# A change to a kernel

A Trainium2 kernel in raw Bass. Each change is traced through the code before it is run; then its result is given, and at the end why.

## The inputs

From the reference program:

~~~python
kernel_name = 'mk_prb_d4_jaxref_r8_f3f353'
~~~

The reference program's inputs, by name, type and shape:

~~~text
L0_attn_x: float32 [4, 256, 512]
L0_attn_wq: float32 [512, 512]
L0_attn_wk: float32 [512, 512]
L0_attn_wv: float32 [512, 512]
L0_attn_wo: float32 [512, 512]
L0_ffn_gate_qweight: int32 [64, 1376]
L0_ffn_gate_scales: float16 [4, 1376]
L0_ffn_gate_zeros: int32 [4, 172]
L0_ffn_up_qweight: int32 [64, 1376]
L0_ffn_up_scales: float16 [4, 1376]
L0_ffn_up_zeros: int32 [4, 172]
L0_ffn_down_qweight: int32 [172, 512]
L0_ffn_down_scales: float16 [11, 512]
L0_ffn_down_zeros: int32 [11, 64]
L1_attn_bv_q: float32 [4, 128]
L1_attn_bv_k: float32 [4, 128]
L1_attn_bv_v: float32 [4, 128]
L1_ffn_W: float32 [512, 512]
L1_ffn_b: float32 [512]
L1_ffn_A: float32 [64, 512]
L1_ffn_B: float32 [512, 64]
L1_ffn_gate_w: float32 [4, 512]
L1_ffn_gate_b: float32 [4]
L2_attn_Wqkv: float32 [6144, 512]
L2_attn_Wo: float32 [512, 4096]
L2_ffn_W_base: float32 [512, 512]
L2_ffn_b_base: float32 [512]
L2_ffn_A_w: float32 [16, 512]
L2_ffn_B_w: float32 [512, 16]
L2_ffn_router_w: float32 [8, 512]
L2_ffn_cores: float32 [8, 16, 16]
L3_attn_Wq: float32 [4096, 512]
L3_attn_bq: float32 [4096]
L3_attn_Wk: float32 [1024, 512]
L3_attn_bk: float32 [1024]
L3_attn_Wv: float32 [1024, 512]
L3_attn_bv: float32 [1024]
L3_attn_Wo: float32 [512, 4096]
L3_attn_M: float32 [8, 128, 128]
L3_attn_z: float32 [8, 128]
L3_ffn_weight_packed: int32 [131072]
L3_ffn_scale: float32 [512, 1]
L3_ffn_zero_point: float32 [512, 1]
L3_ffn_bias: float32 [512]
~~~

## The kernel

This version passes the check below. Parts that the changes do not touch are left out, as marked.

~~~python
def build_program(nc, d, out):
    from contextlib import ExitStack
    import concourse.bass as bass
    from concourse import mybir
    F32, F32R = mybir.dt.float32, mybir.dt.float32r
    BF16, F16, I32 = mybir.dt.bfloat16, mybir.dt.float16, mybir.dt.int32
    ACT, ALU, AXIS = mybir.ActivationFunctionType, mybir.AluOpType, mybir.AxisListType
    P = 128
    C = 512
    KT = C // P
    TOK = 1024
    TT = TOK // P
    SEQ = 256
    NB = TOK // SEQ
# ... lines 15 to 30 left out
    with ctx:
# ... lines 32 to 42 left out
        mask_row = keep("mask_row", [P, 2 * P], BF16)
        mask_ts = mask_row[:, P:2 * P]
# ... lines 45 to 49 left out
        PS = ctx.enter_context(nc.psum_tensor("PS", [P, 8, C], F32))
# ... lines 51 to 54 left out
        def sb(stack, name, shape, dt=F32):
            return stack.enter_context(nc.sbuf_tensor(name, list(shape), dt))
# ... lines 57 to 60 left out
        XNB, TB = 4, 3
# ... lines 62 to 145 left out
        with phase() as late:
# ... lines 147 to 158 left out
            with phase() as st:
# ... lines 160 to 166 left out
                    BwT = sb(st2, "BwT", [R2, C])
                    b2 = sb(st2, "b2", [P, C])
                    axr = sb(st2, "axr", [P, TT, R2 + E2])
                    e_m = sb(st2, "e_m", [P, TT])
                    e_p = sb(st2, "e_p", [P, TT, E2])
                    e_s = sb(st2, "e_s", [P, TT])
                    U2 = sb(st2, "U2", [P, TT, E2, R2])
                    UH = sb(st2, "UH", [P, TOK], F32R)
                    UL = sb(st2, "UL", [P, TOK], F32R)
                    GH = sb(st2, "GH", [P, C], F32R)
                    GL = sb(st2, "GL", [P, C], F32R)
                wo3 = sb(st, "wo3", [P, 4, C])
# ... lines 179 to 186 stand in the diff
                E_p = sb(st, "E_p", [P, 12, P])
                PH = sb(st, "PH", [P, 3, C], F32R)
                PL = sb(st, "PL", [P, 3, C], F32R)
                OH = [sb(st, f"OH{p}", [P, 2, C], F32R) for p in range(2)]
                OL = [sb(st, f"OL{p}", [P, 2, C], F32R) for p in range(2)]
                E_nb = sb(st, "E_nb", [P, 8])
                E_sum = sb(st, "E_sum", [P, 8])
                E_rec = sb(st, "E_rec", [P, 8])
                pk3 = wo3[:, 0:2, :].bitcast(I32)
                zp3, sc3 = wo3[:, 2, :], wo3[:, 3, :]
                q3 = sb(st, "q3", [P, C], I32)
                t3 = [t[:, 2 * u:2 * u + 2, :].rearrange("p n t -> p (n t)") for t in (E_T, E_sw) for u in range(2)]
# ... lines 199 to 238 left out
        def sems(prefix, names):
            return {n: sem(f"{prefix}_{n}") for n in names.split()}
        a = sems("a", "table init proj t1 t2 q hi lo tp ev vps vcp sc least exp rec pt pe pd pv inv rt r ot wo_ps x")
        def prepared(b, g, ago=0):
            v = g + 5 - ago
            at = b + v // G0
            if isinstance(at, int) and at >= NB:
                return None
            return b * G0 + v, at, v % G0 // 4, v % 2, v % 4 // 2
# ... lines 248 to 250 left out
        def quarter(b, g):
            at = {3: 0, 4: 1, 5: 2, 6: 3} if b == NB - 1 else {3: 0, 4: 1, 7: 2}
            if b >= 1 and g in at:
                return b - 1, at[g]
            if b >= 2 and g == 0:
                return b - 2, 3
            return None
        def before(b, g, made):
            return sum(1 for n in range(b * G0 + g) if made(n // G0, n % G0))
        def values_before(b, g):
            return 2 + before(b, g, lambda m, n: n in VALUES and prepared(m, n))
        def quarters_before(b, g):
            return before(b, g, quarter)
        FIRST = range(3, G0)
        def order(h):
            return (h % 2) * 2 + h // 2
# ... lines 267 to 273 stand in the diff
        block = ctx.enter_context(nc.Block())
        def after(eng, signal, n):
            if not isinstance(n, int) or n > 0:
                eng.wait_ge(signal, n)
        def finish(eng, n):
            eng.drain().then_inc(phase_done, 1)
            eng.wait_ge(phase_done, 4 * (n - 1))
        def product3(o, sh, sl, mh, ml, first, last, **shared):
            nc.tensor.matmul(o, sl, mh, start=first, stop=False, **shared)
            nc.tensor.matmul(o, sh, ml, start=False, stop=False, **shared)
            return nc.tensor.matmul(o, sh, mh, start=False, stop=last, **shared)
        @block.sync
        def _(sp):
# ... lines 287 to 296 left out
            for t, name in [(identb, "identb"), (mask01, "mask01"), (mask_row, "mask_row"), (shift_k, "shift_k"), (rope2c, "rope2c"), (rope2s, "rope2s")]:
                sp.dma_start(t[tuple(slice(None) for _ in t.shape)], d[name]).then_inc(late_in, 16)
# ... lines 299 to 309 left out
            def load_tile(n, p):
# ... lines 311 to 314 left out
                sp.dma_start(zb[p][:, :, :], d["z1_scratch"][bass.ds(n, 1), :].rearrange("a (c n) -> a c n", c=3).broadcast_to([P, 3, C]))\
                  .then_inc(f[f"in{p}"], 16)
                sp.dma_start(scb[p][:, :, :], d["scales"][bass.ds(n, 1), :].rearrange("a (c n) -> a c n", c=3).broadcast_to([P, 3, C]))\
# ... lines 318 to 327 left out
            def load_whole(t, name, signal):
                sp.dma_start(t[tuple(slice(None) for _ in t.shape)], d[name]).then_inc(signal, 16)
# ... lines 330 to 366 left out
        def _(pool):
# ... lines 368 to 382 left out
            def rotate(unit):
                U = unit[0]
                pool.wait_ge(a["t1"], U + 1)
                pool.wait_ge(a["t2"], U + 1)
                after(pool, a["lo"], U)
                nc.gpsimd.tensor_tensor(A_q[:, :, :], A_T1[:, :, :], A_sw[:, :, :], ALU.add).then_inc(a["q"], 1)
            def stack_rests(unit):
                U, _, _, _, is_k = unit
                pool.wait_ge(a["hi"], U + 1)
                at = D0 if is_k else 2 * D0
                nc.gpsimd.tensor_tensor(STK[:, :, at:at + D0], A_q[:, :, :], STK[:, :, 0:D0], ALU.subtract).then_inc(a["lo"], 1)
# ... lines 394 to 416 left out
            for tt in range(TT):
                pool.wait_ge(f["acc"], (NF - 2) * TT + tt + 1)
                nc.gpsimd.tensor_tensor(X[:, tt, :], X[:, tt, :], F_half[:, tt, :], ALU.add).then_inc(f["x"], 1)
# ... lines 420 to 422 left out
            for tt in range(TT):
# ... lines 424 to 427 left out
                span = slice(tt * P, (tt + 1) * P)
                nc.gpsimd.tensor_tensor(K1[:, :, span], XT1[:, :, span], qk1[:, :].unsqueeze(2).broadcast_to([P, KT, P]), ALU.mult)\
                  .then_inc(c1["k1"], 1)
            for tt in range(TT):
                pool.wait_ge(ffn_x, tt + 1)
                nc.gpsimd.tensor_tensor(X[:, tt, :], X[:, tt, :], b1[:, :], ALU.add).then_inc(bias_in, 1)
# ... lines 434 to 441 left out
            for tt in range(TT):
                pool.wait_ge(ffn_x, TT + tt + 1)
                nc.gpsimd.tensor_tensor(X[:, tt, :], X[:, tt, :], b2[:, :], ALU.add).then_inc(bias_in, 1)
            finish(pool, 5)
            def l2_sines(i, n):
                heads = (slice(0, 4), slice(4, 5))[n]
                pool.wait_ge(e2["sw"], i * 2 + (n + 1))
                nc.gpsimd.tensor_tensor(E_sw[:, heads, :], E_sw[:, heads, :],
                                        rope2s[:, :].unsqueeze(1).broadcast_to([P, heads.stop - heads.start, SEQ]), ALU.mult)\
                  .then_inc(e2["t2"], 1)
# ... lines 452 to 463 left out
            def sum_wo(h):
                pool.wait_ge(g3["woin"], h * 64 + 64)
                after(pool, g3["wsl"], h)
                nc.gpsimd.tensor_tensor(wo3[:, 0, :], wo3[:, 0, :], wo3[:, 1, :], ALU.add).then_inc(g3["s12"], 1)
                nc.gpsimd.tensor_tensor(wo3[:, 2, :], wo3[:, 2, :], wo3[:, 3, :], ALU.add).then_inc(g3["s12"], 1)
                pool.wait_ge(g3["s12"], h * 2 + 2)
                nc.gpsimd.tensor_tensor(G_wo[:, :], wo3[:, 0, :], wo3[:, 2, :], ALU.add).then_inc(g3["s"], 1)
                pool.wait_ge(g3["wsh"], h + 1)
                at = bass.ds(h, 1)
                nc.gpsimd.tensor_tensor(WSL[:, at, :].rearrange("p a n -> p (a n)"), G_wo[:, :],
                                        f32(WSH[:, at, :]).rearrange("p a n -> p (a n)"), ALU.subtract).then_inc(g3["wsl"], 1)
# ... lines 475 to 492 left out
            for tt in range(TT):
                pool.wait_ge(ffn_x, 2 * TT + tt + 1)
                nc.gpsimd.tensor_tensor(X[:, tt, :], X[:, tt, :], b3[:, :], ALU.add).then_inc(bias_in, 1)
# ... lines 496 to 498 left out
        def _(act):
# ... lines 500 to 509 left out
            def normalise(l, XT=None, each=None, first=None, later=None):
# ... lines 511 to 515 left out
                for tt in range(TT):
                    ln_wait(act, l, "tp", tt + 1)
                    bank = PS[:, tt % TB, :].rearrange("p (k t) -> p k t", k=KT)
# ... lines 519 to 523 left out
            for t, name in [(ident, "ident"), (rope0c, "rope0c"), (rope0s, "rope0s")]:
                act.dma_start(t[tuple(slice(None) for _ in t.shape)], d[name]).then_inc(const_in, 16)
# ... lines 526 to 554 left out
            def take_first(t):
                act.wait_ge(a["pt"], t * 2 - 1)
# ... lines 557 to 562 left out
            def exponentials(t, tb):
                e = t % 2
                act.wait_ge(a["least"], t * 2 + (tb + 1))
# ... lines 566 to 568 left out
                for h in range(4):
                    n, at = order(h), (h // 2) * SEQ
# ... lines 571 to 574 left out
                ins.then_inc(a["exp"], 1)
# ... lines 576 to 638 left out
            for t, name in [(bv, "bv"), (bvr, "bvr"), (AG1, "ag1"), (BT1, "bt1"), (b1, "b1"), (gb1, "gb1")]:
                act.dma_start(t[tuple(slice(None) for _ in t.shape)], d[name]).then_inc(small_in, 16)
# ... lines 641 to 651 left out
            for b in range(NB):
# ... lines 653 to 658 left out
                act.wait_ge(c1["pv"], 2 * b)
# ... lines 660 to 679 left out
            def l2_slot(g, j, step, one, two, first_heads=None, next_heads=None, more_heads=None, between=None):
                i, q = g * NB + j, 1 - j % 2
                if step:
                    act.wait_ge(e2["pq"], i + 1)
# ... lines 684 to 687 left out
                if one:
                    for tb in range(2):
                        act.wait_ge(e2["least"], i * 2 + (tb - 1))
                        if two:
                            act.wait_ge(e2["pt"], i * 2 + (tb - 3))
                        for h in range(4):
                            at = (h % 2) * SEQ
# ... lines 695 to 698 left out
                        last.then_inc(e2["exp"], 1)
                if step:
                    act.wait_ge(e2["pk"], i + 1)
# ... lines 702 to 707 left out
                if one:
                    for tb, n in ((0, slice(0, 1)), (1, slice(1, 3))):
                        act.wait_ge(e2["pt"], i * 2 + (tb - 1))
                        if two:
                            act.wait_ge(e2["pv"], i * 2 + (tb - 3))
                        copy(PH[:, n, :], PS[:, 3 + n.start:3 + n.stop, :], e2["phi"])
                if step:
                    for n, heads in enumerate((slice(0, 4), slice(4, 5))):
                        act.wait_ge(e2["q"], i * 2 + (n + 1))
                        after(act, e2["sc"], i * 2)
                        nc.scalar.activation(QKH[:, heads, :], E_T[:, heads, :], ACT.Copy, scale=1.0 - 2.0 * n).then_inc(e2["qhi"], 1)
# ... lines 719 to 722 left out
                if step:
                    act.wait_ge(e2["vtp"], i + 1)
                    after(act, e2["pv"], i * 2)
                    copy(VH[:, :, :], PS[:, 2, SEQ:2 * SEQ].rearrange("p (s d) -> p s d", s=2), e2["vhi"])
                if one:
                    for tb in range(2):
                        act.wait_ge(e2["pv"], i * 2 + (tb - 1))
                        if not isinstance(i, int) or i >= 3:
                            act.wait_ge(e2["wo"], i * 2 + (tb - 5))
# ... lines 732 to 734 left out
            def l2_group(g, first, more):
# ... lines 736 to 742 left out
                def wo_heads():
                    if not first:
                        act.wait_ge(e2["wo"], g * 8)
# ... lines 746 to 790 left out
        def _(dve):
# ... lines 792 to 794 left out
            def normalise(l, used=None, between={}):
# ... lines 796 to 800 left out
                V.tensor_scalar(B["var"][:, :], B["mv"][:, :, 1], 1e-5, 0.25, ALU.add, ALU.mult).then_inc(ln["var"], 1)
# ... lines 802 to 806 left out
                V.tensor_tensor(B["tmp"][:, :], B["tmp"][:, :], B["sd"][:, :], ALU.add).then_inc(ln["c"], 1)
# ... lines 808 to 829 left out
            def add_dense(l, tt):
                n = (l - 1) * TT + tt
                dve.wait_ge(ffn_ps, n + 1)
                V.tensor_tensor(X[:, tt, :], X[:, tt, :], PS[:, 4 + tt % 3, :], ALU.add).then_inc(ffn_x, 1)
# ... lines 834 to 838 left out
            def scales0(part, first, last):
# ... lines 840 to 844 left out
                V.tensor_scalar(B["var"][:, span], B["mv"][:, span, 1], 1e-5, 0.25, ALU.add, ALU.mult).then_inc(ln["var"], 1)
# ... lines 846 to 850 left out
                V.tensor_tensor(B["tmp"][:, span], B["tmp"][:, span], B["sd"][:, span], ALU.add).then_inc(ln["c"], 1)
# ... lines 852 to 870 left out
            def zeros_plus_one(c):
# ... lines 872 to 875 left out
                V.tensor_tensor(zq[0:NF, :].rearrange("p (w e) -> p w e", e=8),
                                zw[:, c * C // 8:(c + 1) * C // 8].unsqueeze(2).broadcast_to([NF, C // 8, 8]),
                                zshift[:, :].unsqueeze(1).broadcast_to([NF, C // 8, 8]), ALU.logical_shift_right).then_inc(f["z"], 1)
# ... lines 879 to 881 left out
                V.tensor_scalar(z1[:, c * C:(c + 1) * C], zq[0:NF, :], 1, None, ALU.add).then_inc(f["z"], 1)
# ... lines 883 to 902 left out
            def turn_heads(unit, bank=5):
# ... lines 904 to 911 left out
                ins.then_inc(a["t2"], 1)
                V.tensor_tensor(A_T1[:, :, :], ps, rope0c[:, is_k, tl, :].unsqueeze(1).broadcast_to([P, H0 // 2, D0]), ALU.mult).then_inc(a["t1"], 1)
            def stack_heads(unit):
# ... lines 915 to 919 left out
                at = 2 * D0 if is_k else D0
                both = STK[:, :, 0:at + D0].rearrange("p h (n d) -> p h n d", d=D0)[:, :, 0:at // D0 + 1:at // D0, :]
                V.tensor_copy(both.bitcast(F32R), A_q[:, :, :].unsqueeze(2).broadcast_to([P, H0 // 2, 2, D0])).then_inc(a["hi"], 1)
            def take_second(t):
                dve.wait_ge(a["pt"], t * 2)
                after(dve, a["pv"], t - 1)
                V.tensor_copy(A_pT[:, 4:12, :], PS[:, 6:8, :].rearrange("p n (h t) -> p (n h) t", h=4)).then_inc(a["pd"], 1)
            def take_values(unit, n, bank=5, side=1):
                _, b, half, tl, _ = unit
                dve.wait_ge(a["vps"], n)
                if b >= 1:
                    dve.wait_ge(a["pv"], b * G0 + (4 * half - 4))
# ... lines 932 to 935 left out
            def add_quarter(b, q, n):
                dve.wait_ge(a["wo_ps"], n)
                xt = X[:, b * 2 + q // 2, (q % 2) * HALF:(q % 2 + 1) * HALF]
                V.tensor_tensor(xt, xt, PS[:, 5, HALF:2 * HALF], ALU.add).then_inc(a["x"], 1)
            def add_branch(b, tl):
                dve.wait_ge(a["wo_ps"], quarters_before(NB, 0) + (tl + 1))
                V.tensor_tensor(X[:, b * 2 + tl, :], X[:, b * 2 + tl, :], PS[:, 3 - tl, :], ALU.add).then_inc(a["x"], 1)
            def take_outputs(t):
                n = t // 2 - 1
                out = OT0s[n // KT % 2][:, n % KT, :]
                dve.wait_ge(a["pv"], t)
                dve.wait_ge(a["r"], n + 1)
                V.tensor_tensor(out, out, PS[:, 4, 0:SEQ], ALU.mult).then_inc(a["ot"], 1)
            def least(t, tb):
                dve.wait_ge(a["sc"], t * 2 + (tb + 1))
                V.tensor_reduce(A_nb[:, 4 * tb:4 * tb + 4],
                                PS[:, 2 * tb:2 * tb + 2, :].rearrange("p n (h s) -> p (n h) s", h=2)[:, :, 0:(tb + 1) * P],
                                AXIS.X, ALU.min).then_inc(a["least"], 1)
            def invert_sums(t):
                n = t // 2 + 1
                dve.wait_ge(a["exp"], t * 2 + 2)
# ... lines 957 to 959 left out
                V.tensor_copy(A_rec[:, :, :, :, :], A_inv[:, :, :, :].unsqueeze(4).broadcast_to([P, 2, 4, 2, D0])).then_inc(a["rec"], 1)
# ... lines 961 to 1034 left out
            def value_bindings():
                chain(V.scalar_tensor_tensor(vrow[:, :, :], bvr[:, :, :], -1.0, bvr[:, :, :], ALU.mult, ALU.max), c1["c"])
                chain(V.tensor_reduce(vr_al[:, :], vrow[:, :, :], AXIS.X, ALU.add), c1["c"])
                chain(V.tensor_scalar(vr_al[:, :], vr_al[:, :], 1.0 / P, None, ALU.mult), c1["c"])
                chain(V.tensor_scalar(vr_sg[:, :, :], bvr[:, :, :], 0.0, 2.0, ALU.is_ge, ALU.mult), c1["c"])
                chain(V.tensor_scalar(vr_sg[:, :, :], vr_sg[:, :, :], -1.0, None, ALU.add), c1["c"])
                chain(V.tensor_tensor(vr_sg[:, :, :], vr_sg[:, :, :], vr_al[:, :].unsqueeze(2).broadcast_to([P, 4, P]), ALU.mult), c1["c"])
                chain(V.tensor_tensor(vr_sg[:, :, :], vr_sg[:, :, :], bvr[:, :, :], ALU.subtract), c1["c"])
                chain(V.tensor_tensor(vrow[:, :, :], vr_sg[:, :, :], bvr[:, :, :], ALU.add), c1["c"])
            def key_bindings():
                chain(V.tensor_scalar(bv_sg[:, :], bv[:, :], 0.0, 2.0, ALU.is_ge, ALU.mult), c1["c"])
                dve.wait_ge(c1["al"], 1)
                chain(V.scalar_tensor_tensor(bv_sg[:, :], bv_sg[:, :], -1.0, PS[:, 0, 0:12], ALU.add, ALU.mult), c1["c"])
                chain(V.tensor_tensor(bv_sg[:, :], bv_sg[:, :], bv[:, :], ALU.subtract), c1["c"])
                chain(V.tensor_tensor(bv_q[:, :], bv_sg[:, :], bv[:, :], ALU.add), c1["c"])
# ... lines 1050 to 1061 left out
            def accumulate(n):
                for tt in range(TT):
# ... lines 1064 to 1067 left out
                    else:
                        V.tensor_tensor(F_acc[:, tt, :], F_acc[:, tt, :], share, ALU.add).then_inc(f["acc"], 1)
# ... lines 1070 to 1088 left out
            for tt in range(TT + 2):
                if tt < TT:
                    n = (NF - 2) * TT + tt + 1
                    dve.wait_ge(f["dps"], n)
                    V.tensor_tensor(F_half[:, tt, :], F_acc[:, tt, :], PS[:, 4 + tt % 4, :], ALU.add).then_inc(f["acc"], 1)
# ... lines 1094 to 1105 left out
            chain(V.tensor_tensor(gs, gs, gb1[:, :].unsqueeze(1).broadcast_to([P, TT, E1]), ALU.add), c1["gate"])
            chain(V.tensor_reduce(g_m[:, :], gs, AXIS.X, ALU.max), c1["gate"])
            chain(V.tensor_tensor(g_ne[:, :, :], gs, g_m[:, :].unsqueeze(2).broadcast_to([P, TT, E1]), ALU.is_lt), c1["gate"])
            for k in range(3):
# ... lines 1110 to 1112 left out
                chain(V.tensor_tensor(LA[:, :, r:2 * r], LA[:, :, r:2 * r],
                                      g_ne[:, :, k].unsqueeze(2).broadcast_to([P, TT, r]), ALU.mult), c1["gate"])
            gates = count[0]
            assert gates == 9
            for b in range(NB):
# ... lines 1118 to 1120 left out
                seen = mask01[:, :].unsqueeze(1).broadcast_to([P, 4, P])
                V.tensor_tensor(w0, w0, seen, ALU.mult)
                V.tensor_tensor(w1, w1, seen, ALU.mult).then_inc(c1["mask"], 1)
                for tb in range(2):
                    tt = 2 * b + tb
                    dve.wait_ge(c1["pv"], tt + 1)
                    dve.wait_ge(bias_in, tt + 1)
                    V.tensor_tensor(X[:, tt, :], X[:, tt, :], PS[:, 6 + tb, :], ALU.add).then_inc(c1["xa"], 1)
# ... lines 1129 to 1132 left out
            def route():
# ... lines 1134 to 1137 left out
                chain(V.tensor_tensor(e_p[:, :, :], axr[:, :, R2:R2 + E2], e_m[:, :].unsqueeze(2).broadcast_to([P, TT, E2]),
                                      ALU.subtract), d2["c"])
                dve.wait_ge(d2["ax"], 1)
                chain(V.tensor_reduce(e_s[:, :], e_p[:, :, :], AXIS.X, ALU.add), d2["c"])
                chain(V.reciprocal(e_s[:, :], e_s[:, :]), d2["c"])
                chain(V.tensor_tensor(e_p[:, :, :], e_p[:, :, :], e_s[:, :].unsqueeze(2).broadcast_to([P, TT, E2]), ALU.mult), d2["c"])
                for tt in range(TT):
                    last = V.tensor_tensor(U2[:, tt, :, :], e_p[:, tt, :].unsqueeze(2).broadcast_to([P, E2, R2]),
                                           axr[:, tt, 0:R2].unsqueeze(1).broadcast_to([P, E2, R2]), ALU.mult)
# ... lines 1147 to 1155 left out
            for tt in range(TT):
                dve.wait_ge(d2["up"], tt + 1)
                dve.wait_ge(bias_in, TT + tt + 1)
                V.tensor_tensor(X[:, tt, :], X[:, tt, :], PS[:, 2 + tt % 4, :], ALU.add).then_inc(d2["x"], 1)
            finish(dve, 5)
            def scales3(part):
                B, span = ln3_small, slice(part * TP, (part + 1) * TP)
# ... lines 1163 to 1166 left out
                V.tensor_scalar(B["var"][:, span], B["mv"][:, span, 1], 1e-5, 0.25, ALU.add, ALU.mult).then_inc(ln["var"], 1)
            def inverses3(part):
                B, span = ln3_small, slice(part * TP, (part + 1) * TP)
# ... lines 1170 to 1174 left out
                V.tensor_tensor(B["tmp"][:, span], B["tmp"][:, span], B["sd"][:, span], ALU.add).then_inc(ln["c"], 1)
# ... lines 1176 to 1178 left out
            def scale_rows3(tt):
# ... lines 1180 to 1182 left out
                elif tt == 0:
                    dve.wait_ge(e2["pk"], KV2 * NB)
                V.tensor_scalar(xn3[:, tt % XNB, :], X[:, tt, :], B["mv"][:, tt, 0:1], B["rstd"][:, tt:tt + 1], ALU.subtract, ALU.mult)\
                 .then_inc(ln["xn"], 1)
            def row_rests3(tt):
                ln_wait(dve, 3, "hi", tt + 1)
                span = slice(tt * P, (tt + 1) * P)
# ... lines 1190 to 1192 left out
                dve.wait_ge(small_in, SMALL_F3)
                for k in units:
                    if k:
                        dve.wait_ge(f["t"], 3 * NF + k)
                    V.tensor_scalar(q3[:, :], pk3[:, k // 2, :], 4 * (k % 2), 15, ALU.logical_shift_right, ALU.bitwise_and)\
                     .then_inc(f["q"], 1)
                    dve.wait_ge(f["q"], 3 * NF + k + 1)
                    V.tensor_tensor(t3[k], q3[:, :], zp3, ALU.subtract).then_inc(f["t"], 1)
            def int4_rests():
                for k in range(KT):
                    dve.wait_ge(f["hi"], 3 * NF + k + 1)
                    V.tensor_tensor(W3L[:, k, :], t3[k], f32(W3H[:, k, :]), ALU.subtract).then_inc(f["lo"], 1)
# ... lines 1205 to 1216 stand in the diff
                    dve.wait_ge(e2["exp"], i * 2 + (tb - 1))
                    V.reciprocal(E_rec[:, 4 * tb:4 * tb + 4], E_sum[:, 4 * tb:4 * tb + 4]).then_inc(e2["rec"], 1)
                    dve.wait_ge(e2["rec"], i * 2 + (tb - 1))
                    for h in range(4):
                        blocks = slice(h, h + 1) if tb == 0 else slice(4 + 2 * h, 6 + 2 * h)
                        last = V.tensor_scalar(E_p[:, blocks, :], E_p[:, blocks, :], E_rec[:, 4 * tb + h:4 * tb + h + 1], None, ALU.mult)
                    last.then_inc(e2["pn"], 1)
                def cosines(n, heads):
                    if n == 0:
                        dve.wait_ge(e2["sw"], i * 2 + 1)
                        after(dve, e2["qhi"], i * 2)
                    else:
                        dve.wait_ge(e2["vt"], i + 1)
                    V.tensor_tensor(E_T[:, heads, :], PS[:, 0:3, :].rearrange("p n (h t) -> p (n h) t", h=2)[:, heads, :],
                                    rope2c[:, :].unsqueeze(1).broadcast_to([P, heads.stop - heads.start, SEQ]), ALU.mult)\
                     .then_inc(e2["t1"], 1)
                def rotated(n, heads):
                    dve.wait_ge(e2["t1"], i * 2 + (n + 1))
                    dve.wait_ge(e2["t2"], i * 2 + (n + 1))
                    V.tensor_tensor(E_T[:, heads, :], E_T[:, heads, :], E_sw[:, heads, :], ALU.add).then_inc(e2["q"], 1)
                def rotated_rests(n, heads):
                    dve.wait_ge(e2["qhi"], i * 2 + (n + 1))
                    V.scalar_tensor_tensor(QKL[:, heads, :], E_T[:, heads, :], 1.0 - 2.0 * n, f32(QKH[:, heads, :]), ALU.mult, ALU.subtract)\
                     .then_inc(e2["qlo"], 1)
                def add_branch(tb):
                    dve.wait_ge(e2["wo"], i * 2 + (tb - 3))
                    tt = 2 * ((j - 2) % NB) + tb
                    V.tensor_tensor(X[:, tt, :], X[:, tt, :], PS[:, 7 - tb, :], ALU.add).then_inc(e2["x"], 1)
                Q, K = (0, slice(0, 4)), (1, slice(4, 5))
# ... lines 1246 to 1260 left out
                if one:
                    for tb, n in ((0, slice(0, 1)), (1, slice(1, 3))):
                        dve.wait_ge(e2["phi"], i * 2 + (tb - 1))
                        V.tensor_tensor(PL[:, n, :], PS[:, 3 + n.start:3 + n.stop, :], f32(PH[:, n, :]), ALU.subtract)\
                         .then_inc(e2["plo"], 1)
# ... lines 1266 to 1275 left out
                if step:
                    dve.wait_ge(e2["vhi"], i + 1)
                    V.tensor_tensor(VL[:, :, :], PS[:, 2, SEQ:2 * SEQ].rearrange("p (s d) -> p s d", s=2), f32(VH[:, :, :]),
                                    ALU.subtract).then_inc(e2["vlo"], 1)
                if one:
                    for tb in range(2):
                        dve.wait_ge(e2["ohi"], i * 2 + (tb - 1))
                        V.tensor_tensor(OL[q][:, tb, :], PS[:, 3 + tb, :], f32(OH[q][:, tb, :]), ALU.subtract).then_inc(e2["olo"], 1)
# ... lines 1284 to 1327 left out
            def recall(b, heads):
                for h in heads:
                    n = b * H3 + h
                    if turns(n, 0):
                        dve.wait_ge(g3["qps"], n + 1)
                        after(dve, g3["e"], n)
                        V.tensor_scalar(G_m[:, :], PS[:, h % 2, 0:SEQ], bq3[:, h:h + 1], 0.0, ALU.add, ALU.min).then_inc(g3["m"], 1)
# ... lines 1335 to 1337 left out
                    if turns(n, 0):
# ... lines 1339 to 1341 left out
                        V.tensor_tensor(G_s[h % 2][:, :], G_e[:, :], G_r[:, :], ALU.add).then_inc(g3["sum"], 1)
                    if turns(n, 1):
                        dve.wait_ge(g3["nps"], n)
                        o = PS[:, 3 - h % 2, 0:2 * (P + 1)].rearrange("p (t e) -> p t e", t=2)
                        V.tensor_scalar(G_rec[:, :], o[:, :, P], 1e-6, None, ALU.add).then_inc(g3["rc"], 1)
# ... lines 1347 to 1350 left out
                        V.tensor_tensor(G_o[1 - h % 2][:, :, :], o[:, :, 0:P], G_rec[:, :].unsqueeze(2).broadcast_to([P, 2, P]), ALU.mult)\
                         .then_inc(g3["mul"], 1)
                    if h == 2 and turns(n, H3):
                        dve.wait_ge(g3["wo"], b * H3)
                        for tl in range(2):
                            xt = X[:, bass.ds(b * 2 + (tl - 2), 1), :].rearrange("p a c -> p (a c)")
                            V.tensor_tensor(xt, xt, PS[:, 6 + tl, :], ALU.add).then_inc(g3["xo"], 1)
# ... lines 1358 to 1363 left out
        def _(pe):
            mm = nc.tensor.matmul
            def normalise(l, pairs=False, dense=None, ahead=2, early=None):
                xn = LN[l]["xn"]
                for tt in range(TT + ahead):
                    if tt < TT:
# ... lines 1370 to 1372 left out
                        for k in range(KT):
                            src = xn[:, tt % XNB, k * P:(k + 1) * P]
                            if pairs:
                                at = (k // 2) * 2 * P + k % 2
                                src = xn[:, tt % XNB, at:at + 2 * P - 1:2]
# ... lines 1378 to 1385 left out
            def dense_tile(l, tt, WH, WL):
# ... lines 1387 to 1389 left out
                span = slice(tt * P, (tt + 1) * P)
# ... lines 1391 to 1440 left out
            def weighted_values(t, g, pairs):
# ... lines 1442 to 1446 left out
                for s in range(2):
                    for c in range(4):
# ... lines 1449 to 1453 left out
                        else:
                            last = mm(PS[rows32, 4, P:SEQ], stationary, A_pT[:, 8 + h, :], start=False, stop=(e == 1),
                                      skip_group_check=True, tile_position=(0, 32 * c))
                last.then_inc(a["pv"], 1)
            def sums(t):
                pe.wait_ge(a["rec"], t // 2)
# ... lines 1460 to 1477 left out
            def probabilities(t, g, unit, stacks):
# ... lines 1479 to 1481 left out
                pe.wait_ge(a["exp"], t * 2)
                for tb in range(2):
                    if tb == 0 and unit:
                        pe.wait_ge(a["t1"], unit[0] + 1)
                        pe.wait_ge(a["t2"], unit[0] + 1)
# ... lines 1487 to 1492 left out
                    last.then_inc(a["pt"], 1)
            def scores(t, tb):
# ... lines 1495 to 1497 left out
                if t:
                    pe.wait_ge(a["exp"], t * 2 + (tb - 1))
                elif tb:
                    pe.wait_ge(a["t1"], 4)
                    pe.wait_ge(a["t2"], 4)
                for e in range(2):
                    seen = PS[:, 2 * tb + e, :].rearrange("p (h s) -> p h s", h=2)[:, :, tb * P:(tb + 1) * P]
                    mm(seen, identb[:, :], mask_ts.unsqueeze(1).broadcast_to([P, 2, P]), start=True, stop=False, skip_group_check=True)
                for h in range(4):
                    r, n = rows(g, h)
                    at, bank = (h // 2) * SEQ, 2 * tb + h % 2
                    last = mm(PS[:, bank, at:at + (tb + 1) * P], qT[r, n, tb * P:(tb + 1) * P], kT[r, n, 0:(tb + 1) * P], start=False,
                              stop=(h >= 2), skip_group_check=True)
                last.then_inc(a["sc"], 1)
            def attend(b):
                for g in range(G0):
# ... lines 1514 to 1527 left out
                    if unit and (g in VALUES or piece):
                        pe.wait_ge(a["t1"], unit[0] + 1)
                        pe.wait_ge(a["t2"], unit[0] + 1)
# ... lines 1531 to 1565 left out
            pe.wait_ge(a["exp"], 2 * NB * G0)
# ... lines 1567 to 1580 left out
            def down(n, p, first=False):
                pe.wait_ge(f["lo"], n * 3 + 3)
                pe.wait_ge(f["il"], n * 2 + 2)
                for tt in range(TT):
                    if not first or tt >= 4:
                        pe.wait_ge(f["acc"], n * 8 + (tt - 3))
                    span = slice(tt * P, (tt + 1) * P)
                    product3(PS[:, 4 + tt % 4, :], FIH[p][:, span], FIL[p][:, span], FWH[p][:, 2, :], FWL[p][:, 2, :], True, True)\
                        .then_inc(f["dps"], 1)
            def last_downs():
                for half in range(2):
                    for n, p in ((NF - 2, 1), (NF - 1, 0)):
                        pe.wait_ge(f["lo"], n * 3 + 3)
                        pe.wait_ge(f["il"], n * 2 + 2)
                        if half == 0 and n == NF - 1:
# ... lines 1596 to 1598 left out
                            mm(PS[:, 0, 0:12], inv[:, :], bv_abs[:, :], start=True, stop=True).then_inc(c1["al"], 1)
                        for tt in range(4 * half, 4 * half + 4):
                            if n == NF - 2:
                                pe.wait_ge(f["acc"], n * 8 + (tt - 3))
                            span = slice(tt * P, (tt + 1) * P)
# ... lines 1604 to 1622 left out
            def l1_tile(tt):
# ... lines 1624 to 1626 left out
                at = (tt % 4) * (R1 + E1)
                for k in range(KT):
                    last = mm(PS[:, 3 + 4 * (tt // 4), at:at + R1 + E1], XT1[:, k, tt * P:(tt + 1) * P], AG1[:, k, :], start=(k == 0),
                              stop=(k == KT - 1), skip_group_check=True)
# ... lines 1631 to 1634 left out
            def l1_scores(b):
# ... lines 1636 to 1642 left out
                for h in range(4):
                    mm(PS[:, s + h // 2, (h % 2) * SEQ:(h % 2 + 1) * SEQ], K1[:, h, t0:t0 + P], XT1[:, h, t0:t0 + SEQ], start=True, stop=True,
                       skip_group_check=True)
                for h in range(4):
                    last = mm(PS[:, s + 2, h * P:(h + 1) * P], K1[:, h, t0 + P:t0 + SEQ], XT1[:, h, t0 + P:t0 + SEQ], start=True, stop=True,
                              skip_group_check=True)
                last.then_inc(c1["st"], 1)
            def l1_values(b):
# ... lines 1651 to 1655 left out
                for tb in range(2):
                    span = slice((2 * b + tb) * P, (2 * b + tb + 1) * P)
                    mm(PS[:, 6 + tb, :], LAT[:, span], BT1[:, :], start=True, stop=False, skip_group_check=True)
                    for h in range(4):
                        o = PS[:, 6 + tb, h * P:(h + 1) * P]
                        last = mm(o, A1[:, h * SEQ + tb * P:h * SEQ + (tb + 1) * P], V1[:, 2 * b, h * P:(h + 1) * P], start=False, stop=(tb == 0),
                                  skip_group_check=True)
                        if tb:
                            last = mm(o, A1[:, 1024 + h * P:1024 + (h + 1) * P], V1[:, 2 * b + 1, h * P:(h + 1) * P], start=False, stop=True,
                                      skip_group_check=True)
                    last.then_inc(c1["pv"], 1)
# ... lines 1667 to 1681 left out
            def l2_route(tt):
                if tt == 0:
                    pe.wait_ge(small_in, SMALL_L2)
                at = tt * (R2 + E2)
                for k in range(KT):
                    last = mm(PS[:, 3, at:at + R2 + E2], XT2[:, k, tt * P:(tt + 1) * P], AR2[:, k, :], start=(k == 0), stop=(k == KT - 1),
                              skip_group_check=True)
                if tt == TT - 1:
                    last.then_inc(d2["lo_ps"], 1)
            def l2_dense(tt):
# ... lines 1692 to 1694 left out
                if tt == 0:
                    mm(PS[:, 7, :], coresT[:, :], BwT[:, :], start=True, stop=True).then_inc(d2["g_ps"], 1)
# ... lines 1697 to 1705 left out
            for tt in range(TT):
# ... lines 1707 to 1709 left out
                span = slice(tt * P, (tt + 1) * P)
                product3(PS[:, 2 + tt % 4, :], UH[:, span], UL[:, span], GH[:, :], GL[:, :], True, True).then_inc(d2["up"], 1)
            finish(pe, 5)
            def rows3(tt):
# ... lines 1714 to 1716 left out
                elif tt == 0:
                    pe.wait_ge(e2["t1"], 2 * KV2 * NB)
                    pe.wait_ge(e2["sw"], 2 * KV2 * NB)
                elif tt == 2:
                    pe.wait_ge(e2["vlo"], KV2 * NB)
                for k in range(KT):
                    at = (k // 2) * 2 * P + k % 2
                    last = nc.tensor.transpose(PS[:, tt % TB, k * P:(k + 1) * P], xn3[:, tt % XNB, at:at + 2 * P - 1:2], ident[:, :])
                last.then_inc(ln["tp"], 1)
            def l2_slot(g, j, step, one, two, between=None, behind=None):
                i, p = g * NB + j, j % 2
                def project(units, signal):
                    for u in units:
                        pe.wait_ge(w_lo, g * U_L2_G + (U_L2 + u + 1))
                        for k in range(KT):
                            span, tok = slice(k * P, (k + 1) * P), slice(j * SEQ, (j + 1) * SEQ)
# ... lines 1733 to 1735 left out
                def output(tb):
                    if tb == 0:
                        pe.wait_ge(e2["olo"], i * 2 - 2)
# ... lines 1739 to 1741 left out
                            pe.wait_ge(w_lo, g * U_L2_G + (U_L2 + U_L2_G))
                    for h in range(4):
                        span = slice(h * P, (h + 1) * P)
                        last = product3(PS[:, 7 - tb, :], OH[p][:, tb, span], OL[p][:, tb, span], E_WH[6 + h], E_WL[6 + h],
                                        h == 0, h == 3)
                    last.then_inc(e2["wo"], 1)
                if step:
                    if not isinstance(i, int) or i >= 1:
                        pe.wait_ge(e2["t1"], i * 2 - 1)
                    project(range(4), e2["pq"])
                if one:
                    if two:
# ... lines 1754 to 1769 stand in the diff
                if two:
                    output(0)
                if between is not None:
                    between()
                if one:
                    for tb in range(2):
                        pe.wait_ge(e2["pn"], i * 2 + (tb - 1))
                        for h in range(4):
                            for s in range(tb + 1):
                                last = nc.tensor.transpose(PS[:, 3 + tb + s, h * P:(h + 1) * P],
                                                           E_p[:, h if tb == 0 else 4 + 2 * h + s, :], ident[:, :])
                        last.then_inc(e2["pt"], 1)
# ... lines 1782 to 1785 left out
                if step:
                    pe.wait_ge(e2["vt"], i + 1)
                    pe.wait_ge(e2["t1"], i * 2 + 2)
                    for s in range(2):
                        last = nc.tensor.transpose(PS[:, 2, SEQ + s * P:SEQ + (s + 1) * P], vT2[:, s * P:(s + 1) * P], ident[:, :])
                    last.then_inc(e2["vtp"], 1)
                if one:
                    pe.wait_ge(e2["vlo"], i)
                    for tb in range(2):
                        pe.wait_ge(e2["plo"], i * 2 + (tb - 1))
                        for s in range(tb + 1):
                            last = product3(PS[:, 3 + tb, :], VH[:, s, :], VL[:, s, :], PH[:, tb + s, :], PL[:, tb + s, :], s == 0, s == tb)
                        last.then_inc(e2["pv"], 1)
# ... lines 1799 to 1826 left out
            def through_wo(n, h):
                m = (h - 3) % H3
                pe.wait_ge(g3["lo"], n - 2)
                for tl in range(2):
                    t = slice(tl * P, (tl + 1) * P)
                    last = product3(PS[:, 6 + tl, :], NH3[1 - h % 2][:, t], NL3[1 - h % 2][:, t], WSH[:, m, :], WSL[:, m, :],
                                    m == 0, m == H3 - 1)
                last.then_inc(g3["wo"], 1)
            def recall(b, heads):
                for h in heads:
                    n = b * H3 + h
                    if turns(n, 0):
                        after(pe, g3["sum"], n - 1)
                        tok = bass.ds(b * SEQ, SEQ)
                        for k in range(KT):
                            span = slice(k * P, (k + 1) * P)
# ... lines 1843 to 1853 left out
                    if turns(n, 1):
                        pe.wait_ge(g3["sum"], n)
                        after(pe, g3["mul"], n - 2)
                        for tl in range(2):
                            last = mm(PS[:, 3 - h % 2, tl * (P + 1):(tl + 1) * (P + 1)], G_s[1 - h % 2][:, tl * P:(tl + 1) * P],
                                      MZ[:, (h - 1) % H3, :], start=True, stop=True, skip_group_check=True)
# ... lines 1860 to 1868 left out
def kernel(**inputs):
# ... lines 1870 to 1874 left out
    P, KT, C, NF = 128, 4, 512, 11
# ... lines 1876 to 1881 left out
    def rows(v, n=P):
        return np.broadcast_to(v, (n,) + v.shape)
# ... lines 1884 to 1905 left out
    t0, t2 = angles(256, 16), angles(256, 128)
    cos0 = np.concatenate([np.cos(t0), np.cos(t0)], 1)
    sin0 = np.concatenate([-np.sin(t0), np.sin(t0)], 1)
    cos2 = np.concatenate([np.cos(t2), np.cos(t2)], 1)
    sin2 = np.concatenate([-np.sin(t2), np.sin(t2)], 1)
# ... lines 1911 to 1914 left out
    hidden = np.where(p[None, :] > p[:, None], 1e30, 0.0)
    arrays = dict(
# ... lines 1917 to 1930 left out
        ident=np.eye(P, dtype=f32), identb=np.eye(P, dtype=bf16), mask_row=np.concatenate([np.zeros((P, P)), hidden], 1).astype(bf16),
        mask01=(hidden.T == 0).astype(f32),
        shift_k=(4 * (p % 8)).astype(np.int32)[:, None], shift_n=np.broadcast_to(4 * np.arange(8, dtype=np.int32), (NF, 8)),
# ... lines 1934 to 1946 left out
~~~

## The check

Each version is built for the chip and then run in the instruction-level simulator with its race detector on. The run must end, and the outputs must be finite and agree with the reference within bounds. A version can fail by a data race, a semaphore race, a deadlock, NaN or inf, wrong values, a read of memory that it has not written, or a refusal by the build. The simulator fills memory that was never written with NaN and refuses most reads of bytes that still belong to an earlier tile. The race detector takes semaphore waits and drains, with what follows from them, as order. Queue order serves between TensorE's matmuls and transposes, except in the row-tile case below; on another engine it does not order a compute instruction's write after an earlier compute instruction's read, whatever the distance. It also counts as data races, when nothing orders them, two engines on one PSUM bank and 32-partition quadrant, reads included; two matmuls from different row tiles of one tiling mode into one bank and quadrant; and two Pool instructions in which different Q7 cores both read or both write the same 16 partitions, the cores being counted from each operand's start partition. A wait on an engine's compute instruction covers its earlier compute instructions. Most reads of SBUF or PSUM bytes last written under another tensor's name are refused, padding included.

## Change 1, to the kernel above

~~~diff
--- before.py
+++ after.py
@@ -179,8 +179,8 @@
                 G_wo = sb(st, "G_wo", [P, C])
                 E_T = sb(st, "E_T", [P, 5, SEQ])
                 E_sw = sb(st, "E_sw", [P, 5, SEQ])
-                QKH = sb(st, "QKH", [P, 5, SEQ], F32R)
-                QKL = sb(st, "QKL", [P, 5, SEQ], F32R)
+                QK = sb(st, "QK", [P, 2, 5, SEQ], F32R)
+                QKH, QKL = QK[:, 0, :, :], QK[:, 1, :, :]
                 vT2 = sb(st, "vT2", [P, SEQ])
                 VH = sb(st, "VH", [P, 2, P], F32R)
                 VL = sb(st, "VL", [P, 2, P], F32R)
@@ -267,7 +267,7 @@
         f = sems("f", "zin z zout in0 in1 q t w hi lo gu sg a i ih il dps acc x")
         c1 = sems("c", "abs al c v k1 lo_ps gate st sig mask pv xa lat_ps lat_cp")
         d2 = sems("d", "lo_ps c ax g_ps gh gl tp uh ul up x")
-        e2 = sems("e", "sc least exp rec pn pt phi plo pv ohi olo pq pk sw vt t1 t2 q qhi qlo vtp vhi vlo wo x")
+        e2 = sems("e", "sl sm sc least exp rec pn pt phi plo pv ohi olo pq pk sw vt t1 t2 q qhi qlo vtp vhi vlo wo x")
         g3 = sems("g", "in woin s12 s wsh wsl qps m e r sum nps rc mul tp hi lo wo xo out")
         def turns(n, lag):
             return not isinstance(n, int) or 0 <= n - lag < NB * H3
@@ -1205,12 +1205,19 @@
             def l2_slot(g, j, step, one, two, final=False, between={}):
                 i, q = g * NB + j, 1 - j % 2
                 def maxima(tb):
+                    if tb == 0:
+                        dve.wait_ge(e2["sl"], i)
+                        low = PS[:, 3:5, :].rearrange("p n (h s) -> p (n h) s", h=2)[:, :, P:SEQ]
+                        V.tensor_tensor(E_p[:, 0:4, :], low, mask_ts.unsqueeze(1).broadcast_to([P, 4, P]), ALU.add).then_inc(e2["sm"], 1)
                     dve.wait_ge(e2["sc"], i * 2 + (tb - 1))
                     V.memset(E_seen[:, tb:tb + 1], 0.0)
+                    if tb == 0:
+                        dve.wait_ge(e2["sm"], i)
                     for h in range(4):
                         at = (h % 2) * SEQ
                         seen = PS[:, 3 + 2 * tb + h // 2, at:at + (tb + 1) * P]
-                        last = V.tensor_tensor_reduce(seen, seen, mask_row[:, (1 - tb) * P:2 * P], 1.0, 3e38, ALU.add, ALU.min,
+                        hidden = E_p[:, h, :] if tb == 0 else mask_row[:, :]
+                        last = V.tensor_tensor_reduce(seen, seen, hidden, 1.0, 3e38, ALU.add, ALU.min,
                                                       E_nb[:, 4 * tb + h:4 * tb + h + 1])
                     last.then_inc(e2["least"], 1)
                 def probabilities(tb):
@@ -1754,16 +1761,20 @@
                         pe.wait_ge(e2["olo"], i * 2 - 2)
                         after(pe, e2["x"], i * 2 - 4)
                     pe.wait_ge(e2["qlo"], i * 2)
-                    for tb in range(2):
-                        t = slice(tb * P, (tb + 1) * P)
-                        for h in range(4):
-                            at, bank = (h % 2) * SEQ, 3 + 2 * tb + h // 2
-                            seen = (tb + 1) * P
-                            o = PS[:, bank, at:at + seen]
-                            mm(o, QKL[:, h, t], QKH[:, 4, 0:seen], start=(h % 2 == 0), stop=False, skip_group_check=True)
-                            mm(o, QKH[:, h, t], QKL[:, 4, 0:seen], start=False, stop=False, skip_group_check=True)
-                            last = mm(o, QKH[:, h, t], QKH[:, 4, 0:seen], start=False, stop=True, skip_group_check=True)
-                        last.then_inc(e2["sc"], 1)
+                    for h in range(4):
+                        o = PS[:, 3 + h // 2, (h % 2) * SEQ:(h % 2 + 1) * SEQ].rearrange("p (n s) -> p n s", n=2)
+                        last = mm(o, QKH[:, h, 0:P], QK[:, :, 4, 0:P], start=(h % 2 == 0), stop=False, skip_group_check=True)
+                    last.then_inc(e2["sl"], 1)
+                    for h in range(4):
+                        at = (h % 2) * SEQ
+                        last = mm(PS[:, 3 + h // 2, at:at + P], QKL[:, h, 0:P], QKH[:, 4, 0:P], start=False, stop=True, skip_group_check=True)
+                    last.then_inc(e2["sc"], 1)
+                    for h in range(4):
+                        o = PS[:, 5 + h // 2, (h % 2) * SEQ:(h % 2 + 1) * SEQ]
+                        mm(o, QKL[:, h, P:SEQ], QKH[:, 4, :], start=(h % 2 == 0), stop=False, skip_group_check=True)
+                        mm(o, QKH[:, h, P:SEQ], QKL[:, 4, :], start=False, stop=False, skip_group_check=True)
+                        last = mm(o, QKH[:, h, P:SEQ], QKH[:, 4, :], start=False, stop=True, skip_group_check=True)
+                    last.then_inc(e2["sc"], 1)
                 if step:
                     after(pe, e2["vlo"], i)
                     project(range(4, 6), e2["pk"])
~~~

### Trace

1. The diff, hunk by hunk.
 - Allocation: `QKH` and `QKL`, each [P, 5, SEQ] F32R, become the two halves of one `QK` [P, 2, 5, SEQ].
 - Semaphores: `e2` gains `sl` and `sm`.
 - DVE `maxima(tb)`: for tb=0 it waits on `sl`, adds `mask_ts` to columns P:SEQ of each 256-column part of PSUM banks 3 and 4, writes `E_p[:, 0:4, :]` and increments `sm`. The reduce for tb=0 then takes `E_p[:, h, :]` as its second operand.
 - PE scores: for tb=0, four 256-column matmuls into banks 3 and 4 end with `sl`, then four 128-column matmuls into the same banks end with `sc`. For tb=1, three matmuls per head go to banks 5 and 6 as before, then `sc`.

2. Allocation. Before: 2 × 5 × 256 × 4 = 10240 bytes per partition. After: the same 10240 in one tensor, so no growth. Does anything read bytes under another name? `QKH` and `QKL` are now views of `QK`, and ACT's `QKH[:, heads, :]` and DVE's `QKL[:, heads, :]` write it under that name. Unit 4 (K) is written by the n=1 turn, `slice(4, 5)`. The PE's `pe.wait_ge(e2["qlo"], i * 2)` covers the low half. The low half is made by an instruction that waits for `qhi` of the same n, so the high half is covered too. This closes.

3. Operands of the wide matmul. `QK[:, :, 4, 0:P]` is [128, 2, 128]: the partition is dim 0, then step 1280 with count 2, then step 1 with count 128, 256 moving columns in all. The output part `(h % 2) * SEQ` has 256 columns, viewed as [128, 2, 128], and stays in one bank. The steps are element steps along the partition. The shapes agree, and the same F32R dtype stands on both sides.

4. Accumulation bits, bank 3. For h=0 start=True clears the bank's bits and writes columns 0:256: 0:128 hold qh·kh, 128:256 hold qh·kl. For h=1 start=False meets clear bits in 256:512 and overwrites them. The second loop adds ql·kh with start=False onto 0:128 and 256:384, where the bits are set, so it accumulates. Bank 4 goes the same way with h=2, 3. The Trainium skill's PSUM page gives exactly that rule: without the first flag, add where the bit is set and overwrite where it is clear. The sum qh·kh + ql·kh + qh·kl + mask, completed by the DVE, equals the former three terms plus mask up to rounding. Values close.

5. Semaphore counts. Take i=1, the first trip with `one`. PE adds 1 to `sl`; DVE waits `sl` ≥ 1. DVE adds 1 to `sm` and waits `sm` ≥ 1. `sc` gets two increments; DVE waits 2·1+0−1 = 1 for tb=0 and 2 for tb=1. At i=4: `sl` 4, `sm` 4, `sc` 7 and 8. Later trips keep one increment of `sl` and `sm` per `one` slot, as the existing two-per-slot `sc` counts show. Each new semaphore has one incrementing engine. PE waits on neither, so no cycle arises.

6. `E_p[:, 0:4, :]` as scratch. Who last read it? The PE's transposes for the previous slot, which precede the `sl` matmuls in the PE stream; a wait on `sl` covers them. Those transposes waited on `pn`, which covers the previous normalisation on the DVE. The reduce reads `E_p` behind the `sm` wait, so the write is complete. The later exponentials (lines partly left out) overwrite `E_p` after `act.wait_ge(e2["least"], i * 2 + (tb - 1))`, at i=1 value 1, which the last reduce of tb=0 signals. That reuse is ordered.

7. The legality of the new DVE add: one PSUM input, one SBUF bf16 mask [128, 4, 128] by broadcast, an fp32 SBUF output. The reduce takes one PSUM and one SBUF fp32 input. GpSimd is not involved. `mask_row` was already read by the old reduce, so its load was already waited for. No refusal follows from these lines.

8. Now the PE writes between `sl` and `sc`. Does anything keep them from the DVE read of the low columns? PE at i=1:
 `last.then_inc(e2["sl"], 1)`, then at once `mm(PS[:, 3 + h // 2, at:at + P], QKL[:, h, 0:P], ..., start=False, stop=True, ...)` for h=0..3. These write bank 3 (h=0, 1) and bank 4 (h=2, 3), all 128 partitions.
 DVE at i=1: `dve.wait_ge(e2["sl"], i)`, passes at 1, then reads `PS[:, 3:5, :]...[:, :, P:SEQ]`, that is banks 3 and 4, all 128 partitions, columns 128:256 and 384:512.
 The columns are disjoint from the PE's 0:128 and 256:384, but the bank and all four quadrants are the same.

9. Is there an ordering by another route? The PE has no wait on `sm` anywhere in the printed block, and no wait at all stands between the `sl` increment and the four `QKL` matmuls. In the other direction, the DVE's add precedes its `sc` wait: the order is `sl` wait, add, then `dve.wait_ge(e2["sc"], i * 2 + (tb - 1))`. So neither the matmuls precede the add nor the add the matmuls. The skill's PSUM page says two engines on one bank and quadrant collide even at disjoint columns, reads included; the check counts this as a data race as well.

10. The later reads. The reduce touches banks 3 and 4 after `sc` ≥ 2i−1, which covers all matmuls into them. The tb=1 matmuls go to banks 5 and 6 while the DVE works on 3 and 4, so those banks are apart. The tb=1 reduce waits `sc` ≥ 2i. These are ordered.

11. Weighing. Shapes, bits, counts, scratch reuse and names close. One fault remains: the DVE add on banks 3 and 4, released by `sl`, and the four `QKL` matmuls into the same banks, issued straight after it, with no wait between in either direction. It occurs in every `one` slot from the first on, and does not depend on a particular schedule. The forecast is a data race of the PSUM bank kind.

Verdict before the run: it fails with a data race (chance of passing: 4 in 100).

### Result

The version failed with a data race.

~~~text
PsumBankConflict: PSUM bank conflict (core 0): DVE READ(PS) and the earlier PE WRITE(PS) both use PSUM bank 3, partitions 0-31, and nothing orders them: the earlier instruction is PE instruction #3346 and engine DVE is only synchronized with PE instructions through #3344.
Prior Instruction I-9366 :  PE Matmult out=[dt.float32@PS_set+1792:[[4096, 128], [1, 128]]] in=[dt.float32r@QK_set+1024:[[2560, 128], [1, 128]], dt.float32r@QK_set+1536:[[2560, 128], [1, 128]]] start_tensor_calc=False stop_tensor_calc=True tile_size=(128, 128) tile_position=(0, 0) 
Current Instruction I-4223 : DVE TensorTensor wait:S[e_sl]>=1 out=[dt.float32@E_p_set:[[1536, 128], [1, 512]]] in=[dt.float32@PS_set+1664:[[4096, 128], [256, 4], [1, 128]], dt.bfloat16@mask_row_set+128:[[256, 128], [0, 4], [1, 128]]] op=AluOpType.add  update:S[e_sm]++1
~~~

## Trying a fix

Steps 8 and 9 found it: PE #3346 is the third `QKL` matmul, h=0 in the next slot or h=2 by bank aside, unordered with the DVE add whose `e_sl` wait reaches only #3344. The add must wait for `sc`, whose increment follows all four.

~~~diff
--- before.py
+++ after.py
@@ -268,5 +268,5 @@
         c1 = sems("c", "abs al c v k1 lo_ps gate st sig mask pv xa lat_ps lat_cp")
         d2 = sems("d", "lo_ps c ax g_ps gh gl tp uh ul up x")
-        e2 = sems("e", "sl sm sc least exp rec pn pt phi plo pv ohi olo pq pk sw vt t1 t2 q qhi qlo vtp vhi vlo wo x")
+        e2 = sems("e", "sm sc least exp rec pn pt phi plo pv ohi olo pq pk sw vt t1 t2 q qhi qlo vtp vhi vlo wo x")
         g3 = sems("g", "in woin s12 s wsh wsl qps m e r sum nps rc mul tp hi lo wo xo out")
         def turns(n, lag):
@@ -1206,9 +1206,8 @@
                 i, q = g * NB + j, 1 - j % 2
                 def maxima(tb):
+                    dve.wait_ge(e2["sc"], i * 2 + (tb - 1))
                     if tb == 0:
-                        dve.wait_ge(e2["sl"], i)
                         low = PS[:, 3:5, :].rearrange("p n (h s) -> p (n h) s", h=2)[:, :, P:SEQ]
                         V.tensor_tensor(E_p[:, 0:4, :], low, mask_ts.unsqueeze(1).broadcast_to([P, 4, P]), ALU.add).then_inc(e2["sm"], 1)
-                    dve.wait_ge(e2["sc"], i * 2 + (tb - 1))
                     V.memset(E_seen[:, tb:tb + 1], 0.0)
                     if tb == 0:
@@ -1764,6 +1763,5 @@
                     for h in range(4):
                         o = PS[:, 3 + h // 2, (h % 2) * SEQ:(h % 2 + 1) * SEQ].rearrange("p (n s) -> p n s", n=2)
-                        last = mm(o, QKH[:, h, 0:P], QK[:, :, 4, 0:P], start=(h % 2 == 0), stop=False, skip_group_check=True)
-                    last.then_inc(e2["sl"], 1)
+                        mm(o, QKH[:, h, 0:P], QK[:, :, 4, 0:P], start=(h % 2 == 0), stop=False, skip_group_check=True)
                     for h in range(4):
                         at = (h % 2) * SEQ
~~~

The existing `sc` count 2i-1 now precedes both the add and the reduce, and covers every matmul into banks 3 and 4. The following PE matmuls use banks 5 and 6. PE gains no wait, so no new cycle arises; `sl` disappears with both its uses. Scratch reuse of `E_p` stays ordered through the earlier transposes. The remaining risk is a fault in left-out lines or in the new in-place arithmetic that the bank conflict hid. Chance of passing: 86 in 100.

The patched version passed the check.

The pass confirms that `sc` before the add orders both banks; the patched version was not run on a chip. The patch cures the fault but gives up `sl` and the add's overlap with the `QKL` matmuls. The try's "third `QKL` matmul, h=0 in the next slot or h=2" is false: offset 1792 is bank 3, column 256, the second, h=1. Its "must wait for `sc`" is too strong: a PE wait on `sm` before the `QKL` matmuls would also order them; whether the DVE could always reach its add without a later PE instruction rests on left-out lines.

## Why change 1 failed

The rule is the check's, and the Trainium skill's PSUM page states it too: two engines on one bank and quadrant need an order, disjoint columns and reads included. Before the change the DVE read the scores in banks 3 and 4 only behind `sc`, which followed all their score matmuls. A chip would be harmed where the two overlap in time: the page measures such pairs as `PSUM_COLLISION` with wrong data read. This kernel on a chip: not run.

The trace in hindsight. Steps 8 and 9 decided it, and the failing run bears them out. Step 6 on the exponentials into `E_p`, and step 7 on the `mask_row` load ("was already waited for"), rest on left-out lines. The pass of the patched version, which keeps the `QK` tensor, the wide matmul, the accumulation and the `E_p` scratch, settles those doubts for the check.

To carry over. When a change signals partway through a run of matmuls so that VectorE or ScalarE can start early, check whether later matmuls still write the same PSUM bank and quadrants with nothing to order them against that engine's access; disjoint columns give no protection.
